# A change to a kernel

A Trainium2 kernel in raw Bass. Each change is traced through the code before it is run; then its result is given, and at the end why.

## The inputs

From the reference program:

~~~python
kernel_name = 'mk_gnn_preln_d4_gnn_r32_41b06c'
~~~

The reference program's inputs, by name, type and shape:

~~~text
x: float32 [3125, 96]
src: int32 [103125]
dst: int32 [103125]
edge_attr_64: float32 [103125, 64]
edge_weight: float32 [103125]
L1_gnn_W_e: float32 [256, 96]
L1_gnn_b_e: float32 [96]
L1_gnn_W_n: float32 [256, 96]
L1_gnn_b_n: float32 [96]
L2_gnn_W1: float32 [96, 96]
L2_gnn_b1: float32 [96]
L2_gnn_W2: float32 [96, 96]
L2_gnn_b2: float32 [96]
L2_gnn_gn1_w: float32 [96]
L2_gnn_gn1_b: float32 [96]
L2_gnn_gn1_a: float32 [96]
L2_gnn_gn2_w: float32 [96]
L2_gnn_gn2_b: float32 [96]
L2_gnn_gn2_a: float32 [96]
L3_gnn_W1: float32 [96, 96]
L3_gnn_b1: float32 [96]
L3_gnn_W2: float32 [96, 96]
L3_gnn_b2: float32 [96]
~~~

## The kernel

This version passes the check below. Parts that the changes do not touch are left out, as marked.

~~~python
from contextlib import ExitStack
import concourse.bass as bass
from concourse import mybir
F32, F16, BF16 = mybir.dt.float32, mybir.dt.float16, mybir.dt.bfloat16
I32, I16 = mybir.dt.int32, mybir.dt.int16
ALU = mybir.AluOpType
ACT = mybir.ActivationFunctionType
AX = mybir.AxisListType
P = 128
N, D, E, DE = 3125, 96, 103125, 64
NT = -(-N // P)
NP = NT * P
# ... lines 13 to 15 left out
WIN = 8
NW = NP // WIN
WPT = P // WIN
WC = WIN * NT
CH = 4
FEW = CH - 1
GW = 4
NG = NW // GW
GT = 2 * (GW - 1) + CH
FRONT = 2 * (GW - 1)
SE = 6
NS = 135
LONG = 4
NL = -(-NS // LONG)
TS = NS * SE
TAIL = -(-E // P) - (NS - 1) * SE
QW = 32
NO_NODE = 4000
H0 = 450
TCLAMP = -(-E // P)
ETC = TCLAMP + 16
ETB = TCLAMP + CH
ETK = FRONT + TCLAMP + GT + 2
# ... lines 39 to 42 left out
PARTS = 3
# ... lines 44 to 47 left out
RING = 5
EVAC0 = 7
TG = ((0, 7), (7, 13), (13, 19), (19, 25))
# ... lines 51 to 55 left out
SQ = 3
SPARE = range(13, 18)
class Scope:
    def __init__(self, nc, ctx, stage):
        self.nc, self.ctx, self.stage = nc, ctx, stage
    def sb(self, name, shape, dt):
        return self.ctx.enter_context(self.nc.sbuf_tensor(f"{self.stage}_{name}", shape, dt))
    def ps(self, name, shape, dt=F32):
        return self.ctx.enter_context(self.nc.psum_tensor(f"{self.stage}_{name}", shape, dt))
# ... lines 65 to 73 left out
def edge_ranges(nc, src_cols, dst_cols, dst_rows, w_cols, tab_d, tabs_d, base_d, row_d, pair_d, key, smod, weight, unscale, CT):
    with ExitStack() as ctx:
# ... lines 76 to 84 left out
        ident = m.sb("ident", [P, P], F32)
# ... lines 86 to 114 left out
        s_made = m.sem("constants_made")
# ... lines 116 to 131 left out
        def _(sp):
# ... lines 133 to 135 left out
            sp.wait_ge(s_made, 5)
# ... lines 137 to 147 left out
        def _(pool):
            small = dict(allow_small_or_imprecise_dtypes=True)
            nc.gpsimd.iota(colno[:, :], pattern=[[1, P]], base=0, channel_multiplier=0, **small).then_inc(s_made, 1)
            nc.gpsimd.iota(rowno[:, :], pattern=[[0, P]], base=0, channel_multiplier=1, **small).then_inc(s_made, 1)
            nc.gpsimd.memset(key[:, :], NOCOL).then_inc(s_made, 1)
            nc.gpsimd.memset(smod[:, :], 0.0).then_inc(s_made, 1)
            nc.gpsimd.memset(weight[:, :], 0.0).then_inc(s_made, 1)
            nc.gpsimd.iota(up[:, :], pattern=[[1, ET]], base=1, channel_multiplier=0, **small).then_inc(s_made, 1)
            nc.gpsimd.iota(down[:, :], pattern=[[-1, ET]], base=ET, channel_multiplier=0, **small).then_inc(s_made, 1)
            nc.gpsimd.iota(low[:, :], pattern=[[WIN, GW]], base=0, channel_multiplier=GW * WIN, **small).then_inc(s_made, 1)
            nc.gpsimd.iota(high[:, :], pattern=[[WIN, GW]], base=WIN, channel_multiplier=GW * WIN, **small).then_inc(s_made, 1)
            nc.gpsimd.iota(shift[:, :], pattern=[[2, GW]], base=0, channel_multiplier=0, **small).then_inc(s_made, 1)
            pool.wait_ge(s_part, 1)
            nc.gpsimd.tensor_tensor(rest, weight[:, :], pair[:, 1, :, 0], ALU.subtract).then_inc(s_rest, 1)
        @block.scalar
        def _(act):
            def twice(a, column):
                nc.scalar.activation(pair[:, a, :, :], column.unsqueeze(2).to_broadcast([P, ETK, 2]), ACT.Copy).then_inc(s_part, 1)
# ... lines 166 to 174 left out
        def _(pe):
# ... lines 176 to 182 left out
            pe.transpose(wide[0:1, 0:P], largest[:, :], ident[:, :]).then_inc(s_wide, 1)
# ... lines 184 to 186 left out
        def _(dve):
            do = Chain(dve, s_v)
            dve.wait_ge(s_made, 2)
            do(nc.vector.tensor_tensor(ident[:, :], rowno[:, :], colno[:, :], ALU.is_equal))
# ... lines 191 to 193 left out
            nc.vector.tensor_tensor(spread[:, 0, :, :], ident[:, :].unsqueeze(1).to_broadcast([P, EG, P]),
                                    least[:, :].unsqueeze(2).to_broadcast([P, EG, P]), ALU.mult).then_inc(s_diag, 1)
            do(nc.vector.tensor_reduce(most[:, :], rowsI[:, :, :], AX.X, ALU.max))
            do(nc.vector.tensor_scalar(most[:, :], most[:, :], float(N - 1), None, ALU.min))
            nc.vector.tensor_tensor(spread[:, 1, :, :], ident[:, :].unsqueeze(1).to_broadcast([P, EG, P]),
                                    most[:, :].unsqueeze(2).to_broadcast([P, EG, P]), ALU.mult).then_inc(s_diag, 1)
# ... lines 200 to 206 left out
            dve.wait_ge(s_made, 4)
            do(nc.vector.tensor_scalar(tileI, srcI[:, :], 7, None, ALU.logical_shift_right))
            do(nc.vector.tensor_scalar(srcI[:, :], srcI[:, :], P - 1, None, ALU.bitwise_and))
            do(nc.vector.scalar_tensor_tensor(key[:, edges], dstI[:, :], float(NT), tileI, ALU.mult, ALU.add))
            do(nc.vector.tensor_scalar(key[:, edges], key[:, edges], 0.5, None, ALU.mult))
# ... lines 212 to 224 left out
            dve.wait_ge(s_made, 10)
# ... lines 226 to 236 left out
            do(nc.vector.scalar_tensor_tensor(begin[:, :], r1[:, :], -1.0, shift[:, :], ALU.mult, ALU.subtract))
# ... lines 238 to 242 left out
            do(nc.vector.tensor_tensor(begin[:, :], group[:, 1:GW + 1], shift[:, :], ALU.subtract))
            do(nc.vector.tensor_reduce(group[:, GW + 1:], begin[:, :], AX.X, ALU.max))
            do(nc.vector.scalar_tensor_tensor(begin[:, 0:1], group[:, GW + 1:], float(-FEW), group[:, 0:1],
                                              ALU.add, ALU.is_gt))
            do(nc.vector.scalar_tensor_tensor(group[:, GW + 1:], group[:, GW + 1:], float(-CH), group[:, 0:1],
# ... lines 248 to 255 left out
            do(nc.vector.scalar_tensor_tensor(top[:, :], top[:, :], float(N - 1), base[:, :], ALU.min, ALU.subtract))
# ... lines 257 to 259 left out
            whole, odd = NS // LONG, NS % LONG
            for row, add, of in ((0, 0.0, base), (1, 1.0, spanI)):
                nc.vector.tensor_scalar(stepI[:, 0:whole, row, :], of[:, 0:whole * LONG].rearrange("p (e i) -> p e i", i=LONG),
                                        add, None, ALU.add).then_inc(s_tables, 1)
                nc.vector.tensor_scalar(stepI[:, whole, row, 0:odd], of[:, whole * LONG:],
                                        add, None, ALU.add).then_inc(s_tables, 1)
def build_matrices(nc, tab_d, pair_d, key, smod, weight, unscale, CT, indeg, spare, C_d, W_d):
    NCOL = 3
    HALF = WC // 2
    with ExitStack() as ctx:
        m = Scope(nc, ctx, "build")
        tab = m.sb("tab", [1, NG + 1, GW + 2], I16)
        colsM = m.sb("colsM", [P, HALF, 2], F16)
        colsS = m.sb("colsS", [P, P // 2, 2], F16)
# ... lines 274 to 293 stand in the diff
        s_ready = m.sem("identity_made")
        s_taken = m.sem("waits_taken")
        s_tab = m.sem("table_loaded")
        s_cols = m.sem("target_columns_made")
        s_sw = m.sem("source_columns_loaded")
        s_hot = m.sem("source_onehots")
        s_made = m.sem("target_onehots")
        s_built = m.sem("window_built")
        s_evac = m.sem("window_out")
        s_xstep = m.sem("more_columns_made")
# ... lines 304 to 307 left out
        s_cst = [m.sem(f"C_stored{b}") for b in range(2)]
        s_wst = [m.sem(f"W_stored{r}") for r in range(4)]
        block = ctx.enter_context(nc.Block())
        def group_range(eng, regs, g):
            eng.load(regs, tab[0:1, bass.ds(g, 1), :])
            why = "edge_ranges clamps the tables"
            first = nc.s_assert_within(eng.snap(regs[0]), 0, FRONT + TCLAMP, skip_runtime_bounds_check_because=why)
            ends = [nc.s_assert_within(eng.snap(regs[1 + i]), 1, FRONT + TCLAMP + 1,
                                       skip_runtime_bounds_check_because=why) for i in range(GW)]
            return first, ends
        def group_over(eng, reg, g):
            eng.load([reg], tab[0:1, bass.ds(g, 1), GW + 1:GW + 2])
            return nc.s_assert_within(eng.snap(reg), 0, 2, skip_runtime_bounds_check_because="two flags")
        @block.gpsimd
        def _(pool):
            small = dict(allow_small_or_imprecise_dtypes=True)
            nc.gpsimd.iota(colsM[:, :, :].rearrange("p a b -> p (a b)"), pattern=[[1, WC]], base=0,
                           channel_multiplier=0, **small).then_inc(s_const, 1)
            nc.gpsimd.iota(colsS[:, :, :].rearrange("p a b -> p (a b)"), pattern=[[1, P]], base=0,
                           channel_multiplier=0, **small).then_inc(s_const, 1)
            nc.gpsimd.iota(rowh, pattern=[[0, P]], base=0, channel_multiplier=1, **small).then_inc(s_const, 1)
            nc.gpsimd.iota(bases[:, 1, :], pattern=[[HALF, GW]], base=-GW * HALF, channel_multiplier=0,
                           **small).then_inc(s_const, 1)
            nc.gpsimd.memset(stride[:, :], float(GW * HALF)).then_inc(s_const, 1)
            pool.wait_ge(s_const, 5)
            pool.wait_ge(s_tab, 16)
            reg = pool.alloc_register("pool_bound")
            def columns(b, g):
                pool.load([reg], tab[0:1, bass.ds(g, 1), 0:1])
# ... lines 337 to 349 stand in the diff
                        key[:, bass.ds(t + 2 * odd, 2 * CH)].rearrange("p (i c) -> p i c", c=CH).unsqueeze(3).to_broadcast([P, 2, CH, 2]),
                        at.unsqueeze(2).unsqueeze(3).to_broadcast([P, 2, CH, 2]), ALU.subtract).then_inc(s_cols, 1)
                pool.wait_ge(s_cols, n + 3)
                pool.sem_inc(s_taken, 1)
            with pool.Fori(0, NG // 2) as pair:
                columns(0, pair * 2)
                columns(1, pair * 2 + 1)
            columns(0, NG)
        @block.sync
        def _(sp):
            sp.dma_start(tab[:, :, :], tab_d[0:NG + 1, :].rearrange("(o q) b -> o q b", o=1)).then_inc(s_tab, 16)
            reg = sp.alloc_register("sp_bound")
            def columns(b, g):
                sp.load([reg], tab[0:1, bass.ds(g, 1), 0:1])
                t = nc.s_assert_within(sp.snap(reg), 0, FRONT + TCLAMP,
                                       skip_runtime_bounds_check_because="edge_ranges clamps the tables")
                sp.dma_start(sw[:, b, :, :, :].rearrange("p a t z -> p a (t z)"),
                             pair_d[:, :, bass.ds(t * 2, 2 * GT)]).then_inc(s_sw, 16)
            def store(j, b):
                for u in range(WPT):
# ... lines 370 to 376 stand in the diff
                            columns(u // GW % 2, g + 2)
                    sp.wait_ge(s_evac, j * (2 * WPT) + 2 * u + 2 + EVAC0)
# ... lines 379 to 385 stand in the diff
            columns(1, 1)
            with sp.Fori(0, NT // 2) as pair:
                store(pair * 2, 0)
                store(pair * 2 + 1, 1)
            store(NT - 1, 0)
            for b in range(2):
                sp.wait_ge(s_cst[b], 16 * (NT // 2 + 1 - b) + 1)
            for r in range(4):
                sp.wait_ge(s_wst[r], 16 * (NW // 4) + 1)
        @block.vector
        def _(dve):
            dve.wait_ge(s_const, 5)
            nc.vector.tensor_tensor(ident[:, :], rowh, colsS[:, :, :].rearrange("p a b -> p (a b)"), ALU.is_equal).then_inc(s_ready, 1)
            nc.vector.tensor_scalar(colsM[:, :, :], colsM[:, :, :], 0.5, None, ALU.mult).then_inc(s_ready, 1)
            dve.wait_ge(s_ready, 2)
            dve.wait_ge(s_tab, 16)
            regs = [dve.alloc_register(f"dve_bound{r}") for r in range(GW + 2)]
            over = dve.alloc_register("dve_over")
            more = dve.alloc_register("dve_more")
            dve.reg_mov(more, 0)
# ... lines 406 to 439 stand in the diff
                dve.wait_ge(s_xstep, n + 3)
                nc.vector.tensor_tensor(Mx[:, :], colsM[:, :, :].rearrange("p a b -> p (a b)"),
                                        kx[:, :].to_broadcast([P, WC]), ALU.is_equal).then_inc(s_xstep, 1)
                nc.vector.tensor_tensor(restx[:, 0:1], weight[:, bass.ds(t, 1)], wx[:, 0:1], ALU.subtract).then_inc(s_xstep, 1)
                dve.wait_ge(s_xstep, n + 5)
                nc.vector.tensor_copy(wx[:, 1:2], restx[:, 0:1]).then_inc(s_xstep, 1)
                dve.wait_ge(s_xstep, n + 6)
# ... lines 447 to 477 stand in the diff
            for b in range(2):
                pe.sem_inc(s_cst[b], 1)
            for r in range(4):
                pe.sem_inc(s_wst[r], 1)
            pe.wait_ge(s_tab, 16)
            pe.wait_ge(s_ready, 2)
            regs = [pe.alloc_register(f"pe_bound{r}") for r in range(GW + 2)]
            over = pe.alloc_register("pe_over")
            more = pe.alloc_register("pe_more")
            pe.reg_mov(more, 0)
            def products(b, i, tiles):
                for u in tiles:
# ... lines 490 to 496 stand in the diff
            def more_products(i):
                for part in range(PARTS):
                    out = win[:, i, 0:WC] if part == 0 else win[:, i, WC:2 * WC]
                    mm = pe.matmul(out, Sx[:, part, :], Mx[:, :], start=False, stop=False, skip_group_check=True)
                return mm
            def turn(j, b):
                pe.wait_ge(s_ct, j * len(TG) + len(TG))
# ... lines 504 to 519 stand in the diff
                        with pe.If(past > 1):
                            first, ends = group_range(pe, regs, g)
                            with pe.If(ends[i] > first + (2 * i + CH)):
                                with pe.Fori(first + (2 * i + CH), ends[i], 1):
                                    pe.reg_add(more, more, 1)
                                    pe.wait_ge(s_xmade, pe.snap(more))
                                    more_products(i).then_inc(s_xused, 1)
                        products(q % 2, i, range(FEW - 1, FEW)).then_inc(s_built, 1)
                        if before and q == 0 and i == 1:
                            turn(j - 1, 1 - b)
            node_tile(0, 0, False)
            with pe.Fori(0, NT // 4) as four:
                for u in range(4):
                    node_tile(four * 4 + 1 + u, (1 + u) % 2, True)
            turn(NT - 1, 0)
        @block.scalar
        def _(act):
            act.preload_act_table(ACT.Copy)
            def turned(j, g):
                first, end = TG[g]
                act.wait_ge(s_tp, j * len(TG) + g + 1)
                nc.scalar.activation(CT[:, bass.ds(j, 1), first * P:end * P],
                                     tp[:, g, 0:end - first, :].rearrange("p k d -> p (k d)").unsqueeze(1), ACT.Copy,
                                     accum_out=indeg[:, bass.ds(j * len(TG) + g, 1)]).then_inc(s_ct, 1)
# ... lines 544 to 551 stand in the diff
                    nc.scalar.activation(Wwin[:, u % 4, :], win[:, u % 4, WC:2 * WC], ACT.Copy,
                                         scale=unscale[:, :]).then_inc(s_evac, 1)
                    if before and u in (3, 5, 7, 9):
                        turned(j - 1, (u - 3) // 2)
            act.wait_ge(s_ready, 2)
            node_tile(0, 0, False)
            with act.Fori(0, NT // 2) as pair:
                node_tile(pair * 2 + 1, 1, True)
                node_tile(pair * 2 + 2, 0, True)
            for g in range(len(TG)):
                turned(NT - 1, g)
def layernorm_relu(nc, do, act_do, x, out, stat, scratch, eps=LN_EPS):
# ... lines 564 to 566 left out
    do(nc.vector.tensor_tensor(out, x, mean.unsqueeze(2).to_broadcast([P, NT, D]), ALU.subtract))
# ... lines 568 to 572 left out
    do(nc.vector.scalar_tensor_tensor(out, out, 0.0, rstd.unsqueeze(2).to_broadcast([P, NT, D]), ALU.max, ALU.mult))
def propagate(nc, x_in, x, CT, indeg, src_cols, We, be, Wn, bn, ident, first, P_d, Q_d):
# ... lines 575 to 578 left out
    with ExitStack() as ctx:
# ... lines 580 to 582 left out
        U = m.sb("U", [P, 2, NT, 2, D], F16)
        one = m.sb("one", [P, 1], F16)
# ... lines 585 to 601 left out
        tp = m.ps("tp", [P, 512])
        deg = tp
# ... lines 604 to 630 left out
        def _(sp):
            sp.dma_start(x[:, :, :], x_in.rearrange("(k p) f -> p k f", p=P)).then_inc(s_x, 16)
            for i, (w, b) in enumerate(((We, be), (Wn, bn))):
                sp.dma_start(Wt[:, 0, i * D:(i + 1) * D], w[0:D, :]).then_inc(s_w, 16)
                sp.dma_start(Wt[:, 1, i * D:(i + 1) * D], w[D:2 * D, :]).then_inc(s_w, 16)
                sp.dma_start(bias[:, i * D:(i + 1) * D],
                             b.rearrange("(o f) -> o f", o=1).to_broadcast([P, D])).then_inc(s_w, 16)
            sp.dma_start(first[:, :], src_cols[:, 0:SE]).then_inc(s_w, 16)
# ... lines 639 to 649 left out
        def _(pool):
            small = dict(allow_small_or_imprecise_dtypes=True)
            nc.gpsimd.iota(ident[:, :], pattern=[[1, P]], base=0, channel_multiplier=0, **small).then_inc(s_c, 1)
            nc.gpsimd.iota(rowno[:, :], pattern=[[0, 1]], base=0, channel_multiplier=1, **small).then_inc(s_c, 1)
        @block.vector
        def _(dve):
# ... lines 656 to 663 left out
            do(nc.vector.tensor_scalar(ident[:, :], ident[:, :], rowno[:, :], None, ALU.is_equal))
# ... lines 665 to 676 left out
            do(nc.vector.tensor_tensor(g[:, :, :], h[:, :, :], gd[:, :].unsqueeze(2).to_broadcast([P, NT, D]), ALU.mult))
# ... lines 678 to 680 left out
            do(nc.vector.tensor_tensor(h[:, :, :], h[:, :, :], U[:, 0, :, 0, :], ALU.subtract))
# ... lines 682 to 687 left out
            def moments(q):
# ... lines 689 to 692 left out
                do(nc.vector.tensor_tensor(g[:, t, :], x[:, t, :], mean[:, t].unsqueeze(2).to_broadcast([P, 5, D]), ALU.subtract))
# ... lines 694 to 697 left out
            def normal(q):
# ... lines 699 to 701 left out
                do(nc.vector.scalar_tensor_tensor(g[:, t, :], g[:, t, :], 0.0, rstd[:, t].unsqueeze(2).to_broadcast([P, 5, D]),
# ... lines 703 to 731 left out
            def step(nxt, at, n):
                for k in range(NT):
# ... lines 734 to 737 left out
                    nc.vector.tensor_tensor(d[:, k % RING, :], v[:, k % RING, :], U[:, nxt, k, 0, :], ALU.subtract).then_inc(s_d, 1)
# ... lines 739 to 744 left out
        def _(act):
# ... lines 746 to 758 left out
            def last_step():
                for k in range(STEPS):
# ... lines 761 to 765 left out
                    if 0 <= t < NT:
                        act.wait_ge(s_tp, t + 1)
                        nc.scalar.activation(hT[:, t % 2, :], tp[0:D, 0:P], ACT.Copy).then_inc(s_hT, 1)
# ... lines 769 to 792 left out
        def _(pe):
# ... lines 794 to 796 left out
            for k in range(NT):
                for t in range(NT):
                    mm = pe.matmul(deg[:, k:k + 1], CT[:, t, k * P:(k + 1) * P], one[:, :],
                                   start=(t == 0), stop=(t == NT - 1))
            mm.then_inc(s_deg, 1)
            def node_tile(cur, k, n):
                pe.wait_ge(s_lo, n + k + 1)
                pe.wait_ge(s_s, n + k + 1)
                for t in range(NT):
                    if k == 0:
                        pe.wait_ge(s_u, n + t + 1)
                    mm = pe.matmul(acc[:, k % RING, 0:2 * D], CT[:, t, k * P:(k + 1) * P],
                                   U[:, cur, t, :, :].rearrange("p a f -> p (a f)"),
                                   start=(t == 0), stop=(t == NT - 1))
                mm.then_inc(s_acc, 1)
# ... lines 812 to 814 left out
            def last_step(cur):
                for k in range(NT + PROD):
# ... lines 817 to 819 left out
                    if 0 <= t < NT:
# ... lines 821 to 823 left out
                        pe.transpose(tp[0:D, 0:P], g[:, t, :], ident[:, :]).then_inc(s_tp, 1)
# ... lines 825 to 838 left out
def gated_edges(nc, src_cols, dst_cols, w_cols, attr, We, Wn, tabs_d, base_d, row_d, P_d, Q_d, ident, first_srcs, x, wdeg):
    D2 = 2 * D
    DK = DE + QW
    DG = D + 2
    with ExitStack() as ctx:
        m = Scope(nc, ctx, "layer1")
        aggT = m.sb("aggT", [DG, NP], F32)
# ... lines 846 to 854 left out
        strides = m.sb("strides", [P, NP // QW + 1], F32)
# ... lines 856 to 869 left out
        G = m.sb("G", [P, 2, SE, DG], F32)
# ... lines 871 to 883 left out
        s_taken = m.sem("waits_taken")
# ... lines 885 to 910 left out
        def step_ranges(eng, reg):
            return nc.s_assert_within(eng.snap(reg), 1, NP // QW, skip_runtime_bounds_check_because=why)
        def four_steps(eng, bases, counts, turn):
            eng.load(bases + counts, tab[0:1, bass.ds(turn, 1), :])
        def keep_three(eng, past, regs):
            for a, b in zip(past, regs[LONG - 3:]):
# ... lines 917 to 919 left out
        def past(b, v):
            return nc.s_assert_within(b + v * QW, 0, N - 1, skip_runtime_bounds_check_because=why)
        @block.sync
        def _(sp):
            bases = [sp.alloc_register(f"sp_base{r}") for r in range(LONG)]
# ... lines 925 to 938 left out
            def loads(j, s):
                two = slice(2 * j, 2 * j + 2)
                edges = bass.ds(s * (SE * P), 2 * SE * P)
                sp.wait_ge(s_z, s + 2)
                sp.sem_inc(s_taken, 1)
                sp.dma_start(rows[DE:DK, two, :].rearrange("p i e -> p (i e)"),
                             row_d[:, edges].to_broadcast([QW, 2 * SE * P])).then_inc(s_pair[j], 16)
                sp.dma_start(left[0:DE, two, :].rearrange("p i e -> p (i e)"), attr[:, edges]).then_inc(s_pair[j], 16)
                for i in range(2 * j, 2 * j + 2):
                    sp.dma_start(right[DE:DK, i, :], Q_d[bass.ds(step_base(sp, bases[i]), QW), :]).then_inc(s_pair[j], 16)
            def more_loads(base, count):
                b = step_base(sp, base)
                n = step_ranges(sp, count)
                with sp.If(n > 1):
                    with sp.Fori(1, n, 1) as v:
                        sp.wait_ge(s_xz, sp.snap(more) + 1)
                        sp.sem_inc(s_taken, 1)
                        sp.reg_add(more, more, 1)
                        sp.dma_start(rightx[DE:DK, :], Q_d[bass.ds(past(b, v), QW), :]).then_inc(s_xQ, 16)
            four_steps(sp, bases, counts, 0)
            loads(0, 0)
            with sp.Fori(0, NL - 1) as four:
                loads(1, four * LONG + 2)
                for i in range(2):
                    more_loads(bases[i], counts[i])
# ... lines 964 to 974 left out
        def _(pool):
# ... lines 976 to 978 left out
            nc.gpsimd.iota(strides[:, :], pattern=[[QW, NP // QW + 1]], base=0, channel_multiplier=0, **small).then_inc(s_c, 1)
            for s in range(NS):
# ... lines 981 to 985 left out
                for u in range(tiles(s)):
                    at_u = first_srcs[:, u:u + 1] if s == 0 else srcs[:, s * SE + u:s * SE + u + 1]
                    nc.gpsimd.indirect_dma_start(
                        R[:, i, u, :], None, P_d,
                        bass.IndirectOffsetOnAxis(ap=at_u, axis=0)).then_inc(s_R[i], 16)
        @block.vector
        def _(dve):
            do = Chain(dve, s_v)
            bases = [dve.alloc_register(f"dve_base{r}") for r in range(LONG)]
# ... lines 995 to 1001 left out
            def turned(i, s, turn):
                if i % 2 == 0:
                    dve.wait_ge(s_pair[i // 2], turn * 64 + 64)
                nc.vector.tensor_scalar(left[DE:DK, i, :], rows[DE:DK, i, :], offs[DE:DK, bass.ds(s, 1)], None,
                                        ALU.is_equal).then_inc(s_hT, 1)
            def more_turned(i, s, count):
                n = step_ranges(dve, count)
                with dve.If(n > 1):
                    with dve.Fori(1, n, 1) as v:
# ... lines 1011 to 1015 left out
                        nc.vector.tensor_scalar(leftx[DE:DK, :], rows[DE:DK, i, :], offx[DE:DK, :], None,
                                                ALU.is_equal).then_inc(s_xT, 1)
                    dve.wait_ge(s_xz, dve.snap(more_t) + 1)
                    dve.sem_inc(s_taken, 1)
            def onehots(h, s):
                nc.vector.tensor_copy(G[:, h, :, D:D + 1], ew[:, bass.ds(s * SE, SE)].unsqueeze(2))
                nc.vector.tensor_tensor(hot[:, h, :, :], slots[:, :].unsqueeze(1).to_broadcast([P, SE, QW]),
                                        near[:, bass.ds(s * SE, SE)].unsqueeze(2).to_broadcast([P, SE, QW]),
                                        ALU.is_equal)
# ... lines 1025 to 1029 left out
            def logs(h, i, s):
# ... lines 1031 to 1034 left out
                nc.vector.scalar_tensor_tensor(z[:, h, 0:n, 0:D], R[:, i, 0:n, 0:D], 0.0, y[:, h, 0:n, 0:D],
                                               ALU.min, ALU.subtract).then_inc(s_ms, 1)
# ... lines 1037 to 1044 left out
            def accumulate(h, s, base, count):
# ... lines 1046 to 1051 left out
                first = (s + 2) * SE
                if not isinstance(s, int):
                    first = nc.s_assert_within(first, 0, TS + SE,
                                               skip_runtime_bounds_check_because="one range before the first step")
                with dve.If(n > 1):
                    with dve.Fori(1, n, 1) as v:
                        dve.reg_add(more_a, more_a, 1)
                        nc.vector.tensor_tensor(nearx[:, :], near[:, bass.ds(first, SE)],
                                                strides[:, bass.ds(v, 1)].to_broadcast([P, SE]), ALU.subtract).then_inc(s_xnear, 1)
                        dve.wait_ge(s_xnear, dve.snap(more_a))
                        nc.vector.tensor_tensor(hotx[:, :, :], slots[:, :].unsqueeze(1).to_broadcast([P, SE, QW]),
                                                nearx[:, :].unsqueeze(2).to_broadcast([P, SE, QW]),
                                                ALU.is_equal).then_inc(s_xhot, 1)
# ... lines 1065 to 1068 left out
                        dve.sem_inc(s_taken, 1)
# ... lines 1070 to 1168 left out
        def _(pe):
# ... lines 1170 to 1176 left out
            bases = [pe.alloc_register(f"pe_base{r}") for r in range(LONG)]
# ... lines 1178 to 1188 left out
            def sums(i, s, turn, count):
# ... lines 1190 to 1200 left out
                with pe.If(n > 1):
                    with pe.Fori(1, n, 1):
# ... lines 1203 to 1205 left out
                        for u in range(last + 1):
                            mm = pe.matmul(out[u], leftx[:, u * P:(u + 1) * P], rightx[:, :], start=False, stop=False,
                                           skip_group_check=True)
                        mm.then_inc(s_xz, 1)
# ... lines 1210 to 1212 left out
            def aggregate(h, s, count):
# ... lines 1214 to 1217 left out
                for u in range(last + 1):
                    mm = pe.matmul(acc[h][0:DG, 0:QW], G[:, h, u, :], hot[:, h, u, :], start=(u == 0), stop=(u == last))
                mm.then_inc(s_seg, 1)
                with pe.If(n > 1):
                    with pe.Fori(1, n, 1):
                        pe.reg_add(more_s, more_s, 1)
                        pe.wait_ge(s_xhot, pe.snap(more_s))
                        for u in range(last + 1):
                            mm = pe.matmul(acc[h][0:DG, 0:QW], G[:, h, u, :], hotx[:, u, :], start=(u == 0),
                                           stop=(u == last))
                        mm.then_inc(s_xseg, 1)
# ... lines 1229 to 1244 left out
            for k in range(NT):
                q = k // 5
                mm = pe.transpose(turn[q // 3][:, q % 3, k % 5 * DG:(k % 5 + 1) * DG], aggT[:, k * P:(k + 1) * P],
                                  ident[0:DG, 0:DG])
                if k % 5 == 4:
                    mm.then_inc(s_turn, 1)
# ... lines 1251 to 1270 left out
def residual_gcn(nc, x, ident, C_d, layers):
    slots, last = turn_plan()
    halves = (range(0, NT // 2), range(NT // 2, NT))
    with ExitStack() as ctx:
# ... lines 1275 to 1296 left out
        tp = m.ps("tp", [P, 512])
# ... lines 1298 to 1330 left out
        def _(sp):
            for i, (w, b, gw, gb, ga) in enumerate(layers):
                sp.dma_start(W[:, i, :], w).then_inc(s_par, 16)
                for q, vct in enumerate((b, gw, gb, ga)):
                    sp.dma_start(vec[:, i, q, :], vct.rearrange("(o f) -> o f", o=1).to_broadcast([P, D])).then_inc(s_par, 16)
# ... lines 1336 to 1355 left out
        def _(dve):
# ... lines 1357 to 1362 left out
            def centre(q):
# ... lines 1364 to 1366 left out
                nc.vector.tensor_tensor(h[:, t, :], x[:, t, :], mean_x[:, t].unsqueeze(2).to_broadcast([P, 5, D]),
                                        ALU.subtract).then_inc(s_xc, 1)
# ... lines 1369 to 1380 left out
            def low(i, q):
                t = piece(q)
                dve.wait_ge(s_hi, 5 * i + q + 1)
                nc.vector.tensor_tensor(U[:, t, 1, :], h[:, t, :], U[:, t, 0, :], ALU.subtract).then_inc(s_U, 1)
# ... lines 1385 to 1417 left out
            def shifted(i):
# ... lines 1419 to 1421 left out
                nc.vector.tensor_tensor(cv[:, 0, :], cv[:, 0, :], mid, ALU.subtract).then_inc(s_cv0, 1)
# ... lines 1423 to 1492 left out
        def _(act):
# ... lines 1494 to 1508 left out
            def turned(i, n):
# ... lines 1510 to 1512 left out
                nc.scalar.activation(hT[:, n % 2, :], tp[0:D, 0:P], ACT.Copy).then_inc(s_hT, 1)
# ... lines 1514 to 1552 left out
        def _(pe):
# ... lines 1554 to 1556 left out
            def turn(i, n):
# ... lines 1558 to 1560 left out
                pe.transpose(tp[0:D, 0:P], agg[:, n % AB, :], ident[:, :]).then_inc(s_tp, 1)
# ... lines 1562 to 1569 left out
            for i in range(NL):
# ... lines 1571 to 1576 left out
                for j in range(FIRST):
                    for k in range(20, NT):
                        mm = product(j, k)
                    mm.then_inc(s_acc, 1)
                if i == 0:
                    pe.wait_ge(s_W, 2)
                for n in range(FIRST, NT):
                    for half in range(2):
# ... lines 1585 to 1593 left out
                        if half == 0:
                            if i == 0:
                                for q, (first, end) in enumerate(CG):
                                    if n == first:
                                        pe.wait_ge(s_C[q], 16 * (end - first))
                            pe.wait_ge(s_agg, i * NT + n - FIRST + 1)
                        for k in halves[half]:
                            mm = product(n, k)
                    mm.then_inc(s_acc, 1)
# ... lines 1603 to 1609 left out
                for n, rows in ((NT - 2, P), (NT - 1, LAST)):
# ... lines 1611 to 1614 left out
                    mm = pe.matmul(tot[:, D:2 * D], ones[0:rows, :], sq[0:rows, n % SQ, :], start=False, stop=(n == NT - 1),
                                   skip_group_check=True)
                mm.then_inc(s_tot, 1)
# ... lines 1618 to 1629 left out
def weighted_gcn(nc, x, W_d, wdeg, layers, out):
    RW = 9
    RT = 3
# ... lines 1633 to 1637 left out
    with ExitStack() as ctx:
# ... lines 1639 to 1642 left out
        V = m.sb("V", [P, NL, NT, D], F32)
        ident = m.sb("ident", [P, P], F32)
# ... lines 1645 to 1651 left out
        part = m.sb("part", [P, 2, D], F32)
        ex = m.sb("ex", [P, 5, D], F32)
        tp = m.ps("tp", [P, 4, 512])
# ... lines 1655 to 1683 left out
        def _(sp):
            for i, (w, b) in enumerate(layers):
                sp.dma_start(W[:, i, :], w).then_inc(s_par, 16)
                sp.dma_start(bias[:, i, :], b.rearrange("(o f) -> o f", o=1).to_broadcast([P, D])).then_inc(s_par, 16)
# ... lines 1688 to 1704 left out
        def _(dve):
# ... lines 1706 to 1711 left out
            def log_softmax(g):
# ... lines 1713 to 1722 left out
                nc.vector.tensor_tensor(x[:, t, :], x[:, t, :], stat[:, 2, t].unsqueeze(2).to_broadcast([P, 5, D]),
                                        ALU.subtract).then_inc(s_fin, 1)
# ... lines 1725 to 1780 left out
        def _(act):
# ... lines 1782 to 1800 left out
            def turned(i, k):
                act.wait_ge(s_tp, i * NT + k + 1)
                nc.scalar.activation(hT[:, k % 2, :], tp[0:D, k % 4, 0:P], ACT.Copy if i == 0 else ACT.Relu).then_inc(s_hT, 1)
# ... lines 1804 to 1825 left out
        def _(pe):
            pe.wait_ge(s_par, 16 * 2 * NL)
            def turned(i, k):
# ... lines 1829 to 1832 left out
                pe.transpose(tp[0:D, k % 4, 0:P], h[:, k, :], ident[:, :]).then_inc(s_tp, 1)
            def product(i, k):
                pe.wait_ge(s_hT, i * NT + k + 1)
                pe.matmul(tp[:, k % 4, P:P + D], hT[:, k % 2, :], W[:, i, :], start=True, stop=True).then_inc(s_pr, 1)
# ... lines 1837 to 1842 left out
            for i in range(NL):
                base = i * NT
                for n in range(NT):
# ... lines 1846 to 1849 left out
                    for k in range(NT):
                        if n == 0:
                            pe.wait_ge(s_V, base + k + 1)
                        mm = pe.matmul(acc[:, n % 4, 0:D], turn[:, (base + n) % RT, k, :], V[:, i, k, :],
                                       start=(k == 0), stop=(k == NT - 1))
                    mm.then_inc(s_acc, 1)
# ... lines 1856 to 1864 left out
def gnn(nc, x, src_cols, dst_cols, dst_rows, attr, w_cols, We, be, Wn, bn, W1, b1, W2, b2,
# ... lines 1866 to 1875 left out
    with ExitStack() as outer:
        o = Scope(nc, outer, "nodes")
        xs = o.sb("x", [P, NT, D], F32)
        ident = o.sb("ident", [P, P], F32)
        first = o.sb("first_sources", [P, SE], I32)
        with ExitStack() as inner:
            g = Scope(nc, inner, "graph")
            indeg = g.sb("indeg", [P, NT * len(TG)], F32)
            CT = g.sb("CT", [P, NT, NP], F16)
            with ExitStack() as ctx:
                m = Scope(nc, ctx, "edges")
                key = m.sb("key", [P, ETK], F32)
# ... lines 1888 to 1933 left out
~~~

## The check

Each version is built for the chip and then run in the instruction-level simulator with its race detector on. The run must end, and the outputs must be finite and agree with the reference within bounds. A version can fail by a data race, a semaphore race, a deadlock, NaN or inf, wrong values, a read of memory that it has not written, or a refusal by the build. The simulator fills memory that was never written with NaN and refuses most reads of bytes that still belong to an earlier tile.

## Change 1, to the kernel above

~~~diff
--- before.py
+++ after.py
@@ -274,20 +274,20 @@
         ident = m.sb("ident", [P, P], F16)
         bases = m.sb("bases", [P, 2, GW], F32)
         stride = m.sb("stride", [P, GW], F32)
-        kw = m.sb("kw", [P, 2, GW, CH, 2], F16)
+        kw = m.sb("kw", [P, 2, CH, GW, 2], F16)
         sw = m.sb("sw", [P, 2, PARTS, GT, 2], F16)
         words = spare[:, :, :].rearrange("p k f -> p (k f)")
-        MW = GW * CH * HALF
-        M = words[:, 0:MW].bitcast(F16).rearrange("p (i c a z) -> p i c a z", i=GW, c=CH, z=2)
-        Wwin = words[:, MW:MW + 4 * WC].rearrange("p (r c) -> p r c", r=4)
+        CW = NP // 2
+        Wwin = words[:, CW:CW + 4 * WC].rearrange("p (r c) -> p r c", r=4)
+        M = m.sb("M", [P, 2, CH, GW, HALF, 2], F16)
         S = m.sb("S", [P, 2, PARTS, GT, P // 2, 2], F16)
-        Cblk = m.sb("Cblk", [P, 2, NT, P], F16)
+        Cblk = [words[:, 0:CW].bitcast(F16).rearrange("p (k d) -> p k d", d=P), m.sb("Cblk", [P, NT, P], F16)]
         kx = m.sb("kx", [P, 1], F16)
         wx = m.sb("wx", [P, PARTS - 1], F16)
         restx = m.sb("restx", [P, 1], F32)
         Mx = m.sb("Mx", [P, WC], F16)
         Sx = m.sb("Sx", [P, PARTS, P], F16)
-        rowh = Cblk[:, 0, 0, :]
+        rowh = Cblk[0][:, 0, :]
         win = m.ps("win", [P, 4, 512])
         tp = m.ps("tp", [P, 4, 8, P], F16)
         s_const = m.sem("constants_made")
@@ -337,13 +337,13 @@
                 t = nc.s_assert_within(pool.snap(reg), 0, FRONT + TCLAMP,
                                        skip_runtime_bounds_check_because="edge_ranges clamps the tables")
                 n = g * NCOL
-                pool.wait_ge(s_made, g * GW + GW + 1)
+                pool.wait_ge(s_hot, g + 1)
                 pool.sem_inc(s_taken, 1)
                 nc.gpsimd.tensor_tensor(bases[:, b, :], bases[:, 1 - b, :], stride[:, :], ALU.add).then_inc(s_cols, 1)
                 pool.wait_ge(s_cols, n + 1)
                 pool.sem_inc(s_taken, 1)
                 for odd in range(2):
-                    pairs = kw[:, b, :, :, :].rearrange("p (i o) c z -> p i o c z", o=2)[:, :, odd, :, :]
+                    pairs = kw[:, b, :, :, :].rearrange("p c (i o) z -> p i o c z", o=2)[:, :, odd, :, :]
                     at = bases[:, b, :].rearrange("p (i o) -> p i o", o=2)[:, :, odd]
                     nc.gpsimd.tensor_tensor(
                         pairs,
@@ -370,7 +370,7 @@
                     if u % GW == 0:
                         g = j * (WPT // GW) + u // GW
                         if u < WPT - GW or not isinstance(j, int):
-                            sp.wait_ge(s_made, g * GW + 1 + 2 * GW)
+                            sp.wait_ge(s_made, g + 2)
                             sp.sem_inc(s_taken, 1)
                             sp.wait_ge(s_sw, (g + 2) * 16)
                             sp.sem_inc(s_taken, 1)
@@ -379,7 +379,7 @@
                     sp.dma_start(W_d[bass.ds(j, 1), :, u * WC:(u + 1) * WC].rearrange("o p c -> p (o c)"),
                                  Wwin[:, u % 4, :]).then_inc(s_wst[u % 4], 16)
                 sp.dma_start(C_d[bass.ds(j, 1), :, :].rearrange("o p c -> p (o c)"),
-                             Cblk[:, b, :, :].rearrange("p k d -> p (k d)")).then_inc(s_cst[b], 16)
+                             Cblk[b].rearrange("p k d -> p (k d)")).then_inc(s_cst[b], 16)
             sp.wait_ge(s_tab, 16)
             columns(0, 0)
             sp.wait_ge(s_sw, 16)
@@ -406,34 +406,22 @@
             TILE = [P, GT, P // 2, 2]
             def sources(b, g):
                 dve.wait_ge(s_sw, g * 16 + 16)
-                nc.vector.tensor_tensor(S[:, bass.ds(b, 1), 0, :, :, :].rearrange("p o t a z -> p (o t) a z"),
-                                        colsS[:, :, :].unsqueeze(1).to_broadcast(TILE),
-                                        sw[:, bass.ds(b, 1), 0, :, :].rearrange("p o t z -> p (o t) z").unsqueeze(2).to_broadcast(TILE),
-                                        ALU.is_equal).then_inc(s_hot, 1)
-            def weighted(b, part, g):
-                if part == 0:
-                    dve.wait_ge(s_hot, g + 1)
-                nc.vector.tensor_tensor(S[:, bass.ds(b, 1), 1 + part, :, :, :].rearrange("p o t a z -> p (o t) a z"),
-                                        S[:, bass.ds(b, 1), 0, :, :, :].rearrange("p o t a z -> p (o t) a z"),
-                                        sw[:, bass.ds(b, 1), 1 + part, :, :].rearrange("p o t z -> p (o t) z").unsqueeze(2).to_broadcast(TILE),
-                                        ALU.mult)
-            def targets(b, i, w, past):
-                def onehots(first, end):
-                    shape = [P, end - first, HALF, 2]
-                    return nc.vector.tensor_tensor(
-                        M[:, i, first:end, :, :], colsM[:, :, :].unsqueeze(1).to_broadcast(shape),
-                        kw[:, bass.ds(b, 1), i, first:end, :].rearrange("p o c z -> p (o c) z").unsqueeze(2).to_broadcast(shape),
-                        ALU.is_equal)
-                dve.wait_ge(s_built, w + 1)
-                dve.sem_inc(s_taken, 1)
-                with dve.If(past > 0):
-                    onehots(FEW, CH)
-                onehots(0, FEW).then_inc(s_made, 1)
+                nc.vector.tensor_tensor(S[:, b, 0, :, :, :], colsS[:, :, :].unsqueeze(1).to_broadcast(TILE),
+                                        sw[:, b, 0, :, :].unsqueeze(2).to_broadcast(TILE), ALU.is_equal).then_inc(s_hot, 1)
+            def targets(b, first, end):
+                shape = [P, (end - first) * GW, HALF, 2]
+                nc.vector.tensor_tensor(M[:, b, first:end, :, :, :].rearrange("p c i a z -> p (c i) a z"),
+                                        colsM[:, :, :].unsqueeze(1).to_broadcast(shape),
+                                        kw[:, b, first:end, :, :].rearrange("p c i z -> p (c i) z").unsqueeze(2).to_broadcast(shape),
+                                        ALU.is_equal)
+            def weighted(b, part):
+                return nc.vector.tensor_tensor(S[:, b, 1 + part, :, :, :], S[:, b, 0, :, :, :],
+                                               sw[:, b, 1 + part, :, :].unsqueeze(2).to_broadcast(TILE), ALU.mult)
             def one_more(b, i, t):
                 dve.wait_ge(s_xused, dve.snap(more) + 1)
                 n = dve.snap(more) * 6
                 dve.reg_add(more, more, 1)
-                nc.vector.tensor_tensor(kx[:, :], key[:, bass.ds(t, 1)], bases[:, bass.ds(b, 1), i], ALU.subtract).then_inc(s_xstep, 1)
+                nc.vector.tensor_tensor(kx[:, :], key[:, bass.ds(t, 1)], bases[:, b, i:i + 1], ALU.subtract).then_inc(s_xstep, 1)
                 nc.vector.tensor_copy(wx[:, 0:1], weight[:, bass.ds(t, 1)]).then_inc(s_xstep, 1)
                 nc.vector.tensor_tensor(Sx[:, 0, :], colsS[:, :, :].rearrange("p a b -> p (a b)"),
                                         smod[:, bass.ds(t, 1)].to_broadcast([P, P]), ALU.is_equal).then_inc(s_xstep, 1)
@@ -447,31 +435,32 @@
                 nc.vector.tensor_tensor(Sx[:, 1:PARTS, :], Sx[:, 0, :].unsqueeze(1).to_broadcast([P, PARTS - 1, P]),
                                         wx[:, :].unsqueeze(2).to_broadcast([P, PARTS - 1, P]), ALU.mult).then_inc(s_xmade, 1)
             def group(b, g):
+                dve.wait_ge(s_built, g * GW + GW)
+                dve.sem_inc(s_taken, 1)
+                sources(b, g)
                 past = group_over(dve, over, g)
-                for i in range(GW):
-                    if i == 0:
-                        dve.wait_ge(s_cols, g * NCOL + NCOL)
-                    targets(b, i, g * GW + i, past)
-                    with dve.If(past > 1):
-                        first, ends = group_range(dve, regs, g)
+                dve.wait_ge(s_cols, g * NCOL + NCOL)
+                dve.sem_inc(s_taken, 1)
+                with dve.If(past > 0):
+                    targets(b, FEW, CH)
+                targets(b, 0, FEW)
+                dve.wait_ge(s_hot, g + 2)
+                weighted(b, 0)
+                weighted(b, 1).then_inc(s_made, 1)
+                with dve.If(past > 1):
+                    first, ends = group_range(dve, regs, g)
+                    for i in range(GW):
                         with dve.If(ends[i] > first + (2 * i + CH)):
                             with dve.Fori(first + (2 * i + CH), ends[i], 1) as t:
                                 one_more(b, i, t)
-                    if i == 0:
-                        dve.wait_ge(s_built, g * GW + GW)
-                        sources(b * -1 + 1, g + 1)
-                    elif i < PARTS:
-                        weighted(b * -1 + 1, i - 1, g + 1)
-            sources(0, 0)
-            for part in range(PARTS - 1):
-                weighted(0, part, 0)
+            dve.sem_inc(s_hot, 1)
             with dve.Fori(0, NG // 2) as pair:
-                with dve.Fori(0, 2) as b:
+                for b in range(2):
                     group(b, pair * 2 + b)
         @block.tensor
         def _(pe):
-            pe.sem_inc(s_built, GW)
-            pe.sem_inc(s_made, 2 * GW)
+            pe.sem_inc(s_built, 2 * GW)
+            pe.sem_inc(s_made, 1)
             pe.sem_inc(s_xused, 1)
             pe.sem_inc(s_evac, EVAC0)
             pe.sem_inc(s_ct, 4)
@@ -490,7 +479,7 @@
                     for part in range(PARTS):
                         out = win[:, i, 0:WC] if part == 0 else win[:, i, WC:2 * WC]
                         mm = pe.matmul(out, S[:, b, part, 2 * i + u, :, :].rearrange("p a z -> p (a z)"),
-                                       M[:, i, u, :, :].rearrange("p a z -> p (a z)"),
+                                       M[:, b, u, i, :, :].rearrange("p a z -> p (a z)"),
                                        start=(u == 0 and part == 0), stop=(u == FEW - 1 and part in (0, PARTS - 1)),
                                        skip_group_check=True)
                 return mm
@@ -504,16 +493,16 @@
                 pe.wait_ge(s_evac, j * (2 * WPT) + 2 * WPT + EVAC0 - 1)
                 for g, (first, end) in enumerate(TG):
                     for k in range(first, end):
-                        mm = pe.transpose(tp[:, g, k - first, :], Cblk[:, b, k, :], ident[:, :])
+                        mm = pe.transpose(tp[:, g, k - first, :], Cblk[b][:, k, :], ident[:, :])
                     mm.then_inc(s_tp, 1)
             def node_tile(j, b, before):
                 for q in range(WPT // GW):
                     g = j * (WPT // GW) + q
                     past = group_over(pe, over, g)
+                    pe.wait_ge(s_made, g + 2)
                     for i in range(GW):
                         w = g * GW + i
                         pe.wait_ge(s_evac, 2 * w + 1)
-                        pe.wait_ge(s_made, w + 1 + 2 * GW)
                         products(q % 2, i, range(FEW - 1))
                         with pe.If(past > 0):
                             products(q % 2, i, range(FEW, CH))
@@ -544,8 +533,8 @@
             def node_tile(j, b, before):
                 act.wait_ge(s_cst[b], (j - b) * 8 + 1)
                 for u in range(WPT):
-                    act.wait_ge(s_built, j * WPT + u + 1 + GW)
-                    nc.scalar.activation(Cblk[:, b, :, u * WIN:(u + 1) * WIN],
+                    act.wait_ge(s_built, j * WPT + u + 1 + 2 * GW)
+                    nc.scalar.activation(Cblk[b][:, :, u * WIN:(u + 1) * WIN],
                                          win[:, u % 4, 0:WC].rearrange("p (d k) -> p k d", d=WIN),
                                          ACT.Copy, scale=0.5).then_inc(s_evac, 1)
                     act.wait_ge(s_wst[u % 4], j * 64 + u // 4 * 16 + 1)
~~~

### Trace

1. The diff, hunk by hunk.
 - Allocation: `kw` becomes `[P, 2, CH, GW, 2]`. `M` leaves `words` for its own `m.sb("M", [P, 2, CH, GW, HALF, 2], F16)`. `Cblk` becomes a list, half 0 in `words[:, 0:CW]` and half 1 in its own tensor. `rowh` follows `Cblk[0]`.
 - Pool: `columns` waits on `s_hot` g+1, and the `kw` view is permuted.
 - Sync: the `columns` wait becomes `s_made` g+2, and the C store uses `Cblk[b]`.
 - Vector: `group` does a whole group at a time. `s_made` rises once per group, `sources` moves from g+1 to g, and `s_hot` gets one seed.
 - Tensor: seeds are `s_built` 8 and `s_made` 1. `products` reads `M[:, b, u, i]`, with one `s_made` wait per group.
 - Scalar: the `s_built` offset becomes 2*GW.

2. Do the views in `words` fit? NT=25 and NP=3200 give CW=1600 words. `Cblk[0]` is 1600 words, or 3200 F16 values, which is 25*128. `Wwin` takes words 1600 to 2400. A spare of [P, 25, 96] F32 has 2400 words, and the old layout (MW=1600) ended at the same word. The views fit and do not overlap.

3. Does SBUF hold the new tensors? WC=200, HALF=100, GT=10, ETK=6+806+10+2=824. Bytes per partition, after the change:
 - outer and graph tensors: `xs` 9600, `ident` 512, `first` 24, `indeg` 25*4*4=400, `CT` 25*3200*2=160000; sum 170536.
 - edge tensors: `key` 824*4=3296. `smod` and `weight` span ETK columns too; their declarations are left out. If all three are tensors of their own, they take 9888 at F32; if both others were only F16, 6592.
 - build, small: `tab` 101*6*2=1212, `colsM` 400, `colsS` 256, `ident` 256, `bases` 32, `stride` 16, `kw` 128, `sw` 2*3*10*2*2=240, `kx`, `wx` and `restx` 10, `Mx` 400, `Sx` 768; sum 3718.
 - `S`: 2*3*10*128*2=15360.
 - `M`: 2*4*4*100*2*2=12800.
 - `Cblk` half: 25*128*2=6400.
 Total, if `smod` and `weight` are tensors of their own: 170536+9888+3718+15360+12800+6400 = 218702, or 215406 with the smaller edge guess.

4. Against the limit: the Trainium skill's SBUF page gives trn2 224 KiB active per partition, less 16 KiB of DMA-descriptor scratch, so about 208 KiB usable. The kernel issues `indirect_dma_start` from Pool, which uses software descriptors, so that ring is needed here. On these guesses the new total is about 5,700 bytes over, and still about 2,400 over under the smaller guess.
 The old version replaces 12800+6400 by one 12800-byte `Cblk`, since `M` lay in the spare: 212302 on the same guess, which fits with a few hundred bytes left. On this guess the limit agrees with the passing code, and the net growth of 6400 does not fit. A larger limit would need a reduced scratch setting, which no printed line shows.

5. Could some counted tensor be dead or shared? `Scope.sb` enters each tensor on an ExitStack. `xs` is in `outer`, `CT` in `inner`, `key` in `ctx`, all open around `build_matrices`, which takes `key`, `CT` and `spare` as arguments. `edge_ranges` has its own ExitStack and is not counted. Nothing in the list can be subtracted by a printed line.

6. Should the build nevertheless admit it, are the group semaphores sound? Group 0: Vector waits `s_built` >= 4, seeded 8. `s_hot` is 1 by seed, so Pool's `columns(0, 0)` starts and raises `s_cols` to 3. `sources` makes `s_hot` 2, satisfying `dve.wait_ge(s_hot, g + 2)`. `weighted(b, 1)` makes `s_made` 2, and Tensor's wait for g=0 is 2.
 Group 2 reuses half 0: `s_built` >= 12 means four finished windows, all of group 0. Group 50 waits for 204, so 196 windows, through group 48. Group 99 waits for 400, or 392 windows, through group 97. Both `S` and `M` halves are free each time.

7. Can Pool overwrite `kw` or `bases` too early? `columns(b, g+2)` waits `s_hot` >= g+3, which includes `sources(g+1)`. That instruction sits behind group g's `targets` and `one_more` on the Vector queue, which the Trainium skill gives as strict FIFO. Pool's last call, g=100, waits for 101, and 1+100 arrives. Scalar's window count (u+1+8 against seed 8) and `turn` are consistent too. No deadlock appears.

8. Are the removed waits all replaced? Formerly `sources` for group 100 waited `s_sw` >= 1616. Now the last Vector wait is at g=99: 1600. Sync at j=24, u=8 has g=98, passes `u < WPT - GW`, waits for 1600 and issues `columns(0, 100)`, the load that takes `s_sw` to 1616.
 The closing Sync waits cover only `s_cst` and `s_wst`. The Trainium skill says completion order on a queue is not FIFO, so these may not prove that load has landed. No printed wait is for `s_sw` >= 1616 before those bytes are freed for the next stage. This is a possible data race; the ending of `Block` is not shown.

9. Are the new operands legal? `M[:, b, first:end]` merges c and i contiguously, 4 or 12 rows of [100, 2]. `kw` merges likewise. Tensor reads 200 contiguous F16 values of `M`. `rowh` is written by Pool's iota before `s_const` 5, and Scalar waits `s_ready` 2 before overwriting it. These places are clean.

10. Weighing. The unawaited `columns(0, 100)` load can matter only when the kernel is built and run. The SBUF excess is met earlier, at allocation, on every schedule: by the sum of step 3 about 218.7 KB is asked of about 208 KiB. The forecast is that the build refuses for lack of space. The main doubt is the exact size of the scratch carveout; with a larger usable space the late load would be the next risk.

Verdict before the run: the build refuses it (chance of passing: 24 in 100).

### Result

The version failed with a semaphore race.

~~~text
SemaphoreRace: DVE (I-1268) increments semaphore 125:build_target_onehots from 2 to 3 and is not ordered after SP (I-412)'s wait for it >= 2, which can be met by PE (I-1513) (incremented it to 1) and also by this update: on hardware the wait may pass after either.
~~~

## Trying a fix

The message says that the Sync wait for `s_made` >= 2 (g=0) can be met with Vector's 2-to-3 increment in place of Tensor's seed. Tensor issues `pe.sem_inc(s_built, 2 * GW)` before `pe.sem_inc(s_made, 1)`. The seed of 8 satisfies Vector's `s_built` waits of 4 and 8, so groups 0 and 1 can finish before the `s_made` seed. Vector's second increment follows neither the Sync wait nor that seed. The change's raised `s_built` seed and lowered `s_made` seed opened this.

A repair must give the count one source: without the seed, group g finishes at g+1. Dropping it needs no ordering between two seeds. Step 8's unawaited `columns(0, 100)` load is a separate doubt, closed by a final Sync wait.

~~~diff
--- before.py
+++ after.py
@@ -371,5 +371,5 @@
                         g = j * (WPT // GW) + u // GW
                         if u < WPT - GW or not isinstance(j, int):
-                            sp.wait_ge(s_made, g + 2)
+                            sp.wait_ge(s_made, g + 1)
                             sp.sem_inc(s_taken, 1)
                             sp.wait_ge(s_sw, (g + 2) * 16)
@@ -389,4 +389,5 @@
                 store(pair * 2 + 1, 1)
             store(NT - 1, 0)
+            sp.wait_ge(s_sw, 16 * (NG + 1))
             for b in range(2):
                 sp.wait_ge(s_cst[b], 16 * (NT // 2 + 1 - b) + 1)
@@ -461,5 +462,4 @@
         def _(pe):
             pe.sem_inc(s_built, 2 * GW)
-            pe.sem_inc(s_made, 1)
             pe.sem_inc(s_xused, 1)
             pe.sem_inc(s_evac, EVAC0)
@@ -500,5 +500,5 @@
                     g = j * (WPT // GW) + q
                     past = group_over(pe, over, g)
-                    pe.wait_ge(s_made, g + 2)
+                    pe.wait_ge(s_made, g + 1)
                     for i in range(GW):
                         w = g * GW + i
~~~

Only Vector now raises `s_made`, so each increment follows those that an earlier wait counted. Sync's last such wait needs 99 and Tensor's needs 100; Vector supplies 100. Loads 0 to 100 bring `s_sw` to 16*101 = 1616, so the added wait ends. No space changes, and the run evidently got past allocation. The remaining risk is another hidden race in the regrouped Vector and Pool work; a pass is more likely than not. Chance of passing: 80 in 100.

The patched version passed the check.

The pass confirms that the check accepts `s_made` with Vector as sole incrementer, not behaviour on a chip, where the patched version was not run. The patch cures the fault for the check and keeps the regrouping. "A repair must give the count one source" is too strong: moving the `s_made` seed before the `s_built` seed also orders Vector's increments after it. Whether the load that the final `s_sw` wait waits for was a gap, the pass does not show.

## Why change 1 failed

The deciding rule, from how the check judges a wait for at least a count: an increment that the wait did not count, and that could stand in for one that it did count, has to come after the wait or after the increments that it did count.

In the passing kernel `s_built` was seeded with GW, so Vector's fifth `s_made` increment needed a finished window and came after the seed. Four increments could not meet Sync's 9 without the seed of 8.

By the code's arithmetic a chip is not harmed (not run): with a seed of 1, a count of g+2 always includes Vector's group g, so the wait can only pass late.

On a chip. Only the checker objects to this; by the code and the pages no harm to the result on a chip follows (not run).

The trace in hindsight. Step 6 failed. It ran group 0, then "Group 2 reuses half 0", skipping group 1. It checked Tensor's wait, which follows the seed on its own queue, and left Sync's wait for the same count, on another queue, unexamined. Asking which increments could make 2, and what orders each, would have shown the two possible pairs.

Steps 4 and 10 were false as a forecast: the build placed everything and the run began. The sum of 218702 recounts from its stated sizes, but it took `smod` and `weight`, whose declarations are left out, for tensors of their own where they are slices of `CT`, and the old total fitting under the limit was taken as confirmation. It could not confirm an upper bound.

Step 8's concern, the unawaited `columns(0, 100)` load, was not what the message named. The patched version waits for that load, so its pass does not show whether the check would have objected without the wait.

To carry over. When a change alters a seed, list for each seeded semaphore with a second incrementing engine every set of increments that can reach each wait, and find the line that orders each increment outside the counted set that could stand in for a counted one after the wait or after the increments counted.
